# A change to a kernel

A Trainium2 kernel in raw Bass. Each change is traced through the code before it is run; then its result is given, and at the end why.

## The inputs

From the reference program:

~~~python
kernel_name = 'mk_gnn_preln_d4_gnn_r32_31e075'
~~~

The reference program's inputs, by name, type and shape:

~~~text
x: float32 [3125, 128]
src: int32 [50000]
dst: int32 [50000]
L0_gnn_W_lin: float32 [128, 128]
L0_gnn_W_agg: float32 [128, 128]
L1_gnn_W_l1: float32 [256, 128]
L1_gnn_b_l1: float32 [256]
L1_gnn_W_r1: float32 [256, 128]
L1_gnn_W_l2: float32 [256, 256]
L1_gnn_b_l2: float32 [256]
L1_gnn_W_r2: float32 [256, 256]
L1_gnn_res1_W: float32 [256, 128]
L1_gnn_res1_b: float32 [256]
L1_gnn_res2_W: float32 [256, 128]
L1_gnn_res2_b: float32 [256]
L1_gnn_fc1_W: float32 [256, 256]
L1_gnn_fc1_b: float32 [256]
L1_gnn_fc2_W: float32 [256, 256]
L1_gnn_fc2_b: float32 [256]
L1_gnn_fc3_W: float32 [128, 256]
L1_gnn_fc3_b: float32 [128]
L2_gnn_W_self: float32 [128, 128]
L2_gnn_b_self: float32 [128]
L2_gnn_W_nei: float32 [128, 128]
L2_gnn_b_nei: float32 [128]
L3_gnn_W: float32 [128, 128]
L3_gnn_W_self: float32 [128, 128]
L3_gnn_a_in: float32 [4, 64]
L3_gnn_a_out: float32 [4, 64]
L3_gnn_bias: float32 [128]
L3_gnn_ln_gamma: float32 [128]
L3_gnn_ln_beta: float32 [128]
~~~

## The kernel

This version passes the check below. Parts that the changes do not touch are left out, as marked.

~~~python
from contextlib import ExitStack
import numpy as np
import concourse.bass as bass
from concourse import mybir
F32 = mybir.dt.float32
F16 = mybir.dt.float16
BF16 = mybir.dt.bfloat16
I32 = mybir.dt.int32
ALU = mybir.AluOpType
ACT = mybir.ActivationFunctionType
AX_X = mybir.AxisListType.X
P = 128
# ... lines 13 to 18 left out
GROUP = 8
SLOTS = 2 * GROUP
LAP = 4
BANDS = 2
BW = NP_ // BANDS
BQ = 4
CELLS = TILES * BANDS
BUCKETS = (TILES, CELLS)
def chunk_bound(buckets):
    lap = LAP * GROUP
    return -(-((N_EDGES + buckets * (P - 1)) // P) // lap) * lap
CH = tuple(chunk_bound(b) for b in BUCKETS)
CHUNKS = max(CH)
ST = tuple(c // SLOTS for c in CH)
GR = tuple(c // GROUP for c in CH)
LP = tuple(c // (GROUP * LAP) for c in CH)
SB = (0, ST[0])
GB = (0, GR[0])
CB = (0, CH[0])
LB = (0, LP[0])
# ... lines 39 to 43 left out
HEADS, HD = 4, 32
H1 = 256
SC = 4 * HEADS
SPLIT = 3
ROW_ATT = D + SPLIT * HEADS
RING1 = 3
NEG_BIG = -float(2.0 ** 100)
BANK = 512
DEG_COL = NP_
LAST = BUCKETS[0] - 1
C_ID, C_TRI, C_TRII, C_IOTA, C_ONE, C_PID = 0, 128, 256, 384, 384 + CHUNKS, 384 + CHUNKS + 128
# ... lines 55 to 59 left out
W_AT = {}
# ... lines 61 to 76 left out
def gnn_kernel(nc, edges, x_in, consts, steps, weights, bias_cols, bias_rows, attn, out):
    with ExitStack() as ctx:
        def sb(name, shape, dt=F32):
            return ctx.enter_context(nc.sbuf_tensor(name, shape, dt))
        def sem(name):
            return ctx.enter_context(nc.semaphore(name))
        def dram(name, shape, dt=F32):
            return nc.dram_tensor(name, shape, dt, kind="Internal").ap()
        PS = ctx.enter_context(nc.psum_tensor("PS", [P, 8 * BANK], F32))
        cst = sb("cst", [P, C_ALL])
        ident, tri, tri_incl = cst[:, C_ID:C_ID + P], cst[:, C_TRI:C_TRI + P], cst[:, C_TRII:C_TRII + P]
        iota = cst[:, C_IOTA:C_IOTA + CHUNKS]
# ... lines 89 to 93 left out
        zeros = sb("zeros", [P, BANK], BF16)
# ... lines 95 to 109 left out
        idx = sb("idx", [P, 2, CHUNKS], I32)
        key = sb("key", [P, 2, CHUNKS])
        tile_off = sb("tile_off", [1, 2, CHUNKS], I32)
        chunk_tile = sb("chunk_tile", [P, 2, CHUNKS], F16)
        tile_sel = sb("tile_sel", [TILES, 2, CHUNKS])
        cnt = sb("cnt", [P, 6, CELLS])
        cnt_i = sb("cnt_i", [P, 2, CELLS], I32)
        col = sb("col", [CELLS, 4])
        col_i = sb("col_i", [CELLS, 2], I32)
# ... lines 119 to 122 left out
        arena = sb("arena", [P, 29600])
        def view(at, width, rows=P):
            return arena[0:rows, at:at + width]
# ... lines 126 to 131 left out
        deg_sum = view(NP_, NP_)
        def three(a):
            return [a[:, s * NP_ // 2:(s + 1) * NP_ // 2].bitcast(BF16).rearrange("p (t f) -> p t f", t=TILES)
                    for s in range(SPLIT)]
        h_flat = h[:, :, :].rearrange("p t f -> p (t f)")
        narrow = three(view(16000, SPLIT * NP_ // 2))
        wide = (three(view(19200, SPLIT * NP_ // 2)),
                [a.bitcast(BF16).rearrange("p (t f) -> p t f", t=TILES)
                 for a in (h_flat[:, 0:NP_ // 2], h_flat[:, NP_ // 2:NP_], view(16000, NP_ // 2))])
        rest2 = view(2 * NP_, 2 * NP_).rearrange("p (c n) -> p c n", c=2)
        strips = [view(24000 + s * NP_ // 2, NP_ // 2).bitcast(F16) for s in range(RING)]
# ... lines 143 to 151 stand in the diff
        back_i = view(28512, CH[0]).bitcast(I32)
        A0 = [view(g * U0 * CHUNKS // 2, U0 * CHUNKS // 2, EP).bitcast(F16).rearrange("p (j c) -> p j c", j=U0)
              for g in range(4)]
        B0 = view(3584, 16 * P, EP).bitcast(F16).rearrange("p (g j k c) -> p g j k c", g=4, j=U0, k=2)
        eq0 = view(5632, 8 * P, EP).bitcast(F16).rearrange("p (g j c) -> p g j c", g=4, j=U0)
# ... lines 157 to 167 stand in the diff
        big = view(0, 9 * EDGE[1])
        OH = view(21056, SLOTS * P).rearrange("p (s e) -> p s e", s=SLOTS)
        sT = view(23104, SLOTS * P // 2).bitcast(BF16).rearrange("p (s e) -> p s e", s=SLOTS)
        ring1 = view(24128, RING1 * GROUP * ROW_ATT).rearrange("p (b j f) -> p b j f", b=RING1, j=GROUP)
        rT = view(27488, 2 * HEADS * P, TILES).rearrange("p (d h e) -> p d h e", d=2, h=HEADS)
        score = view(28928, TILES * SC).rearrange("p (t c) -> p t c", t=TILES)
        ring2 = big[:, 0:RING2 * GROUP * ROW_ATT].rearrange("p (b j f) -> p b j f", b=RING2, j=GROUP)
        G_flat = view(18816, SLOTS * ROW_ATT)
        OH_flat = view(21056, SLOTS * P)
        def heads(at, d):
            return big[:, at * EDGE[d]:(at + 1) * EDGE[d]].rearrange("p (h k) -> p h k", h=HEADS)
        def pairs(at, d):
            return big[:, at * EDGE[d]:(at + 2) * EDGE[d]].rearrange("p (q k) -> p q k", q=2 * HEADS)
        mrb = [big[:, 0:3 * e].bitcast(BF16).rearrange("p (s q k) -> p s q k", s=SPLIT, q=2 * HEADS) for e in EDGE]
        cmax = [heads(3, d) for d in range(2)]
        mr = [pairs(4, d) for d in range(2)]
        ex_rest = [heads(4, d) for d in range(2)]
        er = [pairs(6, d) for d in range(2)]
        exb = [big[:, 6 * e:6 * e + SPLIT * e // 2].bitcast(BF16).rearrange("p (s h k) -> p s h k", s=SPLIT, h=HEADS)
               for e in EDGE]
        ex = [heads(8, d) for d in range(2)]
        sender = [view(16128, e).rearrange("p (h k) -> p h k", h=HEADS) for e in EDGE]
        reset = [view(16128 + e, e // 2).rearrange("p (a k) -> p a k", a=2) for e in EDGE]
        comb = rdeg[:, :].rearrange("p (t f) -> p t f", t=TILES)
        sE = [a[:, 0:SPLIT * e // 2].bitcast(BF16).rearrange("p (k c) -> p k c", c=SPLIT * HEADS)
# ... lines 193 to 198 stand in the diff
        order0 = dram("order0", [P * CH[0], 1], I32)
        T_att = [dram(f"T_att{d}", [NP_, ROW_ATT]) for d in range(2)]
        spill = dram("spill", [P, sum(CH) * ROW_ATT])
        dve_step, act_step, pool_step = sem("dve_step"), sem("act_step"), sem("pool_step")
        loaded_edges, loaded_consts, loaded_x = sem("loaded_edges"), sem("loaded_consts"), sem("loaded_x")
        loaded_w, loaded_b, loaded_steps = sem("loaded_w"), sem("loaded_b"), sem("loaded_steps")
        edges_again = sem("edges_again")
        zeros_ready, x_cleared = sem("zeros_ready"), sem("x_cleared")
        counts_ready, counts_summed = sem("counts_ready"), sem("counts_summed")
        chunks_ready, chunks_summed = sem("chunks_ready"), sem("chunks_summed")
        bounds_ready, tiles_summed = sem("bounds_ready"), sem("tiles_summed")
# ... lines 210 to 239 left out
        proj_summed, proj_ready = sem("proj_summed"), sem("proj_ready")
        score_summed, parts_ready = sem("score_summed"), sem("parts_ready")
        self_summed, self_ready = sem("self_summed"), sem("self_ready")
        rT_summed, rT_ready = sem("rT_summed"), sem("rT_ready")
        sT_summed, sT_ready = sem("sT_summed"), sem("sT_ready")
        masked_ready, reduced = sem("masked_ready"), sem("reduced")
        recv_summed, mr_ready, mrb_ready = sem("recv_summed"), sem("mr_ready"), sem("mrb_ready")
        scores_here, scores_brought = sem("scores_here"), sem("scores_brought")
        landed1 = [sem(f"landed1_{b}") for b in range(RING1)]
        spilled1 = [sem(f"spilled1_{b}") for b in range(RING1)]
# ... lines 250 to 255 stand in the diff
        x_final, stored = sem("x_final"), sem("stored")
        dve_link = linker(nc.vector, dve_step)
        pool_link = linker(nc.gpsimd, pool_step)
        act_link = linker(nc.scalar, act_step)
        block = ctx.enter_context(nc.Block())
        SORT = 7 * BANK
        COUNT, EARLIER, TOTAL, UPTO = SORT, SORT + CELLS, SORT + 2 * CELLS, SORT + 2 * CELLS + 1
        PROD = 4
        def place_views(d):
            m, s, pr, ev, cl, cm, ed = place_at[d]
            c = BUCKETS[d]
            return (view(m, c * EC // 2, EP).bitcast(F16), view(s, c * EC // 2, EP).bitcast(F16),
                    view(pr, PROD * EC, EP).rearrange("p (a b) -> p a b", a=PROD),
                    view(ev, 3 * EC, EP).bitcast(I32).rearrange("p (a b) -> p a b", a=3),
                    view(cl, EC // 2, EP).bitcast(F16), view(cm, CH[d], c),
                    view(ed, 2 * EC, EP).bitcast(I32).rearrange("p (a b) -> p a b", a=2))
        def place_dve(v, d):
# ... lines 273 to 280 left out
            else:
                v.tensor_scalar(ev_i[:, 0, :], src_i, 7, None, ALU.arith_shift_right)
                dve_link(v.tensor_scalar(ev_i[:, 1, :], dst_i, float(BW), None, ALU.is_ge))
                dve_link(v.scalar_tensor_tensor(cell_h, ev_i[:, 0, :], float(BANDS), ev_i[:, 1, :], ALU.mult, ALU.add))
            for t in range(c):
                last = v.tensor_scalar(m3[:, t, :], cell_h, float(t), None, ALU.is_equal)
# ... lines 287 to 295 left out
            dve_link(v.tensor_scalar(n_i, PS[0:EP, COUNT:COUNT + c], float(P - 1), float(P), ALU.add, ALU.max))
# ... lines 297 to 299 left out
            dve_link(v.tensor_scalar(col_i[0:c, 0:1], PS[0:c, TOTAL:TOTAL + 1], float(P - 1), float(P), ALU.add, ALU.max))
# ... lines 301 to 303 left out
            dve_link(v.tensor_copy(col[0:c, 1:2], PS[0:c, UPTO:UPTO + 1]))
            v.tensor_scalar(past, iota[0:c, 0:CH[d]], col[0:c, 1:2], None, ALU.is_ge).then_inc(bounds_ready, 1)
            dve_link(v.tensor_tensor_scan(upto, chunks, chunks, 0.0, ALU.add, ALU.max))
            dve_link(v.tensor_tensor(first, upto, chunks, ALU.subtract))
            dve_link(v.tensor_scalar(first, first, float(P), -1.0, ALU.mult, ALU.add))
            dve_link(v.tensor_tensor(first, first, before, ALU.add))
            v.wait_ge(tiles_summed, d_turn(d))
            cell = PS[:, SORT:SORT + CH[d]]
            if d == 0:
                v.tensor_copy(tile_off[0:1, d, 0:CH[d]], cell[0:1, :])
                dve_link(v.tensor_copy(chunk_tile[:, d, 0:CH[d]], cell))
# ... lines 315 to 322 stand in the diff
                v.memset(cell_end[:, CELLS - 1:CELLS], CH[d])
                dve_link(v.tensor_copy(chunk_tile[:, d, :], key[:, 1, :].bitcast(I32)))
            v.tensor_scalar(tile_sel[:, d, 0:CH[d]], chunk_tile[0:TILES, d, 0:CH[d]], pid[0:TILES, :], None, ALU.is_equal)
            done = prod_before(d)
            for t in range(c):
                if done + t >= PROD:
                    v.wait_ge(prod_used, done + t - PROD + 1)
                v.scalar_tensor_tensor(prod[:, t % PROD, :], s3[:, t, :], first[:, t:t + 1], m3[:, t, :],
                                       ALU.add, ALU.mult).then_inc(prod_ready, 1)
            a, b, v0, v1 = (sort_v[:, i, :] for i in range(4))
            if d == 0:
                dve_link(v.tensor_scalar(ev_i[:, 0, :], dst_i, P - 1, None, ALU.bitwise_and))
                dve_link(v.tensor_scalar(ev_i[:, 1, :], src_i, 256.0, 1.0, ALU.mult, ALU.add))
                dve_link(v.tensor_tensor(packed, ev_i[:, 0, :], ev_i[:, 1, :], ALU.add))
            else:
                dve_link(v.tensor_scalar(ev_i[:, 0, :], src_i, P - 1, None, ALU.bitwise_and))
                v.tensor_scalar(v1, ev_i[:, 0, :], 1.0, None, ALU.add)
                dve_link(v.scalar_tensor_tensor(v0, ev_i[:, 1, :], -float(BW), dst_i, ALU.mult, ALU.add))
# ... lines 341 to 344 left out
            dve_link(v.tensor_scalar(ev_i[:, 2, :], ev_i[:, 0, :], P - 1, None, ALU.bitwise_and))
            if d == 0:
                v.scalar_tensor_tensor(addr, ev_i[:, 2, :], float(CH[0]), ev_i[:, 1, :], ALU.mult, ALU.add) \
# ... lines 348 to 353 left out
        def prod_before(d):
            return CELLS * (1 - d)
# ... lines 356 to 379 left out
        def permute_dve(v):
            def group(i, g, first=False):
                if not first:
                    v.wait_ge(perm0_used, 4 * i + g - 3)
                for j in range(U0):
                    c = bass.ds((4 * i + g) * U0 + j, 1)
                    v.tensor_scalar(A0[g][:, j, :], steps_h[0:EP, 0:CH[1]], sort_v[:, 0, c], None, ALU.is_equal)
                    if j < ACT_COLS:
                        last = v.tensor_scalar(eq0[:, g, j, :], steps_h[0:EP, 0:P], sort_v[:, 1, c], None, ALU.is_equal)
                    else:
                        for k in range(2):
                            last = v.tensor_scalar(B0[:, g, j, k, :], steps_h[0:EP, 0:P], sort_v[:, 1, c],
                                                   sort_v[:, 2 + k, c], ALU.is_equal, ALU.mult)
# ... lines 393 to 399 left out
            v.tensor_scalar(key[:, 1, :], PS[:, 5 * BANK:5 * BANK + CH[1]], -1.0, None, ALU.add)
            v.tensor_scalar(dst_in, PS[:, 4 * BANK:4 * BANK + CH[1]], -1.0, None, ALU.add).then_inc(sorted_ready, 1)
        def permute_act(a):
            with a.Fori(0, LAPS0) as i:
                for g in range(4):
                    a.wait_ge(eq_ready, 4 * i + g + 1)
                    for j in range(ACT_COLS):
                        for k in range(2):
                            c = bass.ds((4 * i + g) * U0 + j, 1)
                            last = a.activation(B0[:, g, j, k, :], eq0[:, g, j, :], ACT.Copy, scale=sort_v[:, 2 + k, c])
                    last.then_inc(payload_ready, 1)
        def permute_pe(t):
            for k in (4, 5):
                clear_bank(t, k)
            with t.Fori(0, LAPS0) as i:
                for g in range(4):
                    t.wait_ge(payload_ready, 4 * i + g + 1)
                    for j in range(U0):
                        for k in range(2):
                            at = (4 + k) * BANK
                            last = add_to(t, PS[:, at:at + CH[1]], B0[:, g, j, k, :], A0[g][:, j, :])
                    last.then_inc(perm0_used, 1)
        def clear_bank(t, k, n=BANK):
            t.matmul(PS[:, k * BANK:k * BANK + n], zeros[:, 0:P], zeros[:, 0:n], start=True, stop=False,
# ... lines 424 to 427 left out
        def add_to(t, where, lhsT, rhs):
            return t.matmul(where, lhsT, rhs, start=False, stop=True, skip_group_check=True)
        def load_row(t, row, least, most):
            regs = [t.alloc_register(f"off{j}_{nc.next_id()}") for j in range(GROUP)]
            t.load(regs, row)
            return [t.snap(g, min_val=least, max_val=most) for g in regs]
        def load_tiles(t, d, c):
            return load_row(t, tile_off[0:1, d, c], 0, TILES - 1)
        def slot(s):
            return PS[:, s * BQ * BANK:(s + 1) * BQ * BANK].rearrange("p (b n) -> p b n", b=BQ)[:, :, 0:BW // BQ]
        def build_dve(v):
            def chunk(i, s, first):
                if not first:
                    v.wait_ge(chunk_done, RING_D * i + s - RING_D + 1)
                v.tensor_scalar(oh_d[s], steps_h, dst_in[:, bass.ds(RING_D * i + s, 1)], None, ALU.is_equal) \
                    .then_inc(dst_ready, 1)
            def sources(i, s, first):
# ... lines 445 to 454 stand in the diff
                for q in range(per):
                    for j in range(RING_D):
                        chunk(s * per + q, j, s == 0 and q == 0)
            with v.Fori(1, GR[1] // RING_S) as i:
                for s in range(RING_S):
                    sources(i, s, False)
                    for q in range(per):
                        for j in range(RING_D):
                            chunk((i * RING_S + s) * per + q, j, False)
        def build_pe(t):
            t.wait_ge(sorted_ready, 1)
            for k in range(2 * BQ):
                clear_bank(t, k)
            with t.Fori(0, GR[1] // RING_S) as i:
# ... lines 469 to 483 stand in the diff
            a.sem_inc(slot_free, BANDS)
            a.wait_ge(sorted_ready, 1)
            for c in range(CELLS):
                end = a.value_load(cell_end[:, c:c + 1], min_val=1, max_val=CH[1])
                a.wait_ge(chunk_done, end)
                if c >= RING_A:
                    a.wait_ge(a_written[c % RING_A], 16 * (c // RING_A))
                s = slot(c % BANDS)
                out_ = stage[c % RING_A].rearrange("p (b n) -> p b n", b=BQ)
                a.copy(out_, s).then_inc(cell_out, 1)
                a.wait_ge(cell_out, c + 1)
                a.activation(s, s, ACT.Copy, scale=0.0).then_inc(slot_free, 1)
        def build_sp(sp):
            for c in range(CELLS):
                k, b = c // BANDS, c % BANDS
                sp.wait_ge(cell_out, c + 1)
                sp.dma_start(A[k * P:(k + 1) * P, b * BW:(b + 1) * BW], stage[c % RING_A]).then_inc(a_written[c % RING_A], 16)
            for s in range(RING_A):
                sp.wait_ge(a_written[s], 16 * len(range(s, CELLS, RING_A)))
        def strips_sp(sp, n):
            for k in range(TILES):
# ... lines 505 to 514 left out
                else:
                    sp.dma_start_transpose(strips[g % RING].unsqueeze(1), A[:, c]).then_inc(strip_here[g % RING], 16)
        def halves_sp(sp):
            sp.wait_ge(strip_used, 2 * TILES)
            for n in range(BANDS * TILES):
# ... lines 520 to 524 left out
        def dense_pe(t, n, ready, aside):
            for k in range(TILES):
# ... lines 527 to 529 left out
                for s in range(SPLIT):
                    for a0 in range(0, NP_, BANK):
                        a1 = min(a0 + BANK, NP_)
# ... lines 533 to 547 left out
        def ht_act(a, n):
            for m in range(HT_BLOCKS):
                w = ht_width(m)
                a.wait_ge(hT_summed, HT_BLOCKS * n + m + 1)
                a.copy(hT[:, m * BANK:m * BANK + w], PS[:, SORT:SORT + w]).then_inc(hT_ready, 1)
# ... lines 553 to 555 left out
        def split_act(a, n):
            a.wait_ge(h_ready, n + 1)
            done = SPLIT_FROM[n]
            def hi(g):
                c0, c1 = SPLITS[g]
                a.copy(narrow[0][:, c0:c1, :], h[:, c0:c1, :]).then_inc(hi_ready, 1)
            def mid(g):
                c0, c1 = SPLITS[g]
                a.wait_ge(mid_rest, done + g + 1)
                a.copy(narrow[1][:, c0:c1, :], rest[:, c0:c1, :]).then_inc(mid_ready, 1)
# ... lines 566 to 605 left out
        def agg_first_dve(v, turn, exact_one):
            v.wait_ge(rdeg_summed, turn)
# ... lines 608 to 612 left out
            v.tensor_tensor(aggT, aggT, rdeg[:, :], ALU.mult).then_inc(agg_ready, 1)
        def sums_act(a, n, turn):
            a.wait_ge(strip_used, (n + 1) * TILES)
            a.copy(aggT, PS[:, 0:NP_]).then_inc(sums_copied, 1)
        def rdeg_pe(t, turn):
            t.wait_ge(strip_counted, TILES * turn)
            t.wait_ge(sums_copied, turn)
            for a0 in range(0, NP_, BANK):
                a1 = min(a0 + BANK, NP_)
                last = t.matmul(PS[:, a0:a1], ones, deg_sum[:, a0:a1], start=True, stop=True)
            last.then_inc(rdeg_summed, 1)
        def h1_turn_pe(t):
            for n in range(TURNS):
# ... lines 626 to 630 left out
                for k in range(4 * m, min(4 * m + 4, TILES)):
                    at = bank * BANK + (k - 4 * m) * P
                    last = t.transpose(PS[:, at:at + P], h1T[:, c, k * P:(k + 1) * P], ident)
                last.then_inc(h1_turned, 1)
        H1_HI = H1_MID = len(SPLITS)
        def h1_of(n):
# ... lines 637 to 639 left out
            bank = PS[:, n % 8 * BANK:n % 8 * BANK + w].rearrange("p (t f) -> p t f", f=P)
            left = rest2[:, c, t0 * P:t1 * P].rearrange("p (t f) -> p t f", f=P)
            return bank, left, [wide[c][s][:, t0:t1, :] for s in range(SPLIT)]
        def h1_split_act(a):
            def hi(n):
                bank, _, p = h1_of(n)
                a.wait_ge(h1_turned, n + 1)
                a.copy(p[0], bank).then_inc(hi_ready, 1)
            def mid(n):
                _, left, p = h1_of(n)
                a.wait_ge(mid_rest, H1_MID + n + 1)
                a.copy(p[1], left).then_inc(mid_ready, 1)
# ... lines 652 to 671 left out
        def wide_pe(t):
            t.wait_ge(lo_ready, H1_LO + TURNS)
            w = BW // BQ
            for n in range(BANDS * TILES):
                b, k = n // TILES, n % TILES
                t.wait_ge(half_here[n % HALVES], 16 * (n // HALVES + 1))
                for c in range(2):
                    if b and k == 0:
                        t.wait_ge(agg_ready, 2 + c + 1)
                    for s in range(SPLIT):
                        for q in range(BQ):
                            at = (c * BQ + q) * BANK
                            last = t.matmul(PS[:, at:at + w], wide[c][s][:, k, :], halves[n % HALVES][:, q * w:(q + 1) * w],
# ... lines 685 to 688 left out
        def wide_dve(v):
            for b in range(BANDS):
                v.wait_ge(half_used, (b + 1) * TILES)
                for c in range(2):
                    n = slice(b * BW, (b + 1) * BW)
                    w = BW // BQ
                    v.tensor_tensor(agg2T[:, c, n].rearrange("p (q n) -> p q n", q=BQ), slot(c),
                                    rdeg[:, n].rearrange("p (q n) -> p q n", q=BQ), ALU.mult).then_inc(agg_ready, 1)
        def bc(a, n):
            return a.unsqueeze(2).to_broadcast([P, a.shape[1], n])
        def norm_dve(v, n, relu):
            src = x if relu else h
            dve_link(v.tensor_reduce(st[:, 0, :], src[:, :, :], AX_X, ALU.add))
            dve_link(v.tensor_scalar(st[:, 0, :], st[:, 0, :], 1.0 / D, None, ALU.mult))
            dve_link(v.tensor_tensor(h[:, :, :], src[:, :, :], bc(st[:, 0, :], D), ALU.subtract))
            dve_link(v.tensor_tensor(scr, h[:, :, :], h[:, :, :], ALU.mult))
# ... lines 705 to 707 left out
            if relu:
                v.scalar_tensor_tensor(h[:, :, :], h[:, :, :], 0.0, bc(st[:, 3, :], D), ALU.max, ALU.mult) \
                    .then_inc(h_ready, 1)
            else:
                dve_link(v.tensor_tensor(h[:, :, :], h[:, :, :], bc(st[:, 3, :], D), ALU.mult))
        def first_norm(p):
# ... lines 714 to 721 left out
            pool_link(p.tensor_scalar(st[:, 0, :], st[:, 0, :], 1.0 / D, None, ALU.mult))
            pool_link(p.tensor_tensor(h[:, :, :], x[:, :, :], bc(st[:, 0, :], D), ALU.subtract))
            pool_link(p.tensor_tensor(halves, h[:, :, :], h[:, :, :], ALU.mult))
# ... lines 725 to 727 left out
            pool_link(p.tensor_tensor(h[:, :, :], h[:, :, :], bc(st[:, 3, :], D), ALU.mult))
# ... lines 729 to 748 left out
        def wt(name, c=0, width=P):
            at = W_AT[name] + c
            return W[:, at:at + width]
        def lin_pe(t, bank, terms, sem_=None):
            for ob in range(2):
                o = PS[:, (bank + ob) * BANK:(bank + ob) * BANK + BLK]
# ... lines 755 to 758 left out
        def elu_act(a, n, X, bname):
            a.wait_ge(lin_ready, n)
            for ob in range(2):
                last = a.activation(blk[:, X, 0, ob, :], PS[:, (2 * X + ob) * BANK:(2 * X + ob) * BANK + BLK], ACT.Exp,
                                    bias=bcol[:, BCOL[bname] + ob:BCOL[bname] + ob + 1])
            last.then_inc(exp_ready, 1)
        def elu_dve(v, n, X, bname, dest, res=None):
            v.wait_ge(exp_ready, n)
            e, o = blk[:, X, 0, :, :], blk[:, X, 1, :, :]
            for ob in range(2):
                last = v.tensor_scalar(o[:, ob, :], PS[:, (2 * X + ob) * BANK:(2 * X + ob) * BANK + BLK],
# ... lines 770 to 777 left out
            for ob in range(2):
                at = (4 + 2 * X + ob) * BANK
                c = BCOL[res[0]] + ob
                last = v.scalar_tensor_tensor(dest[:, ob, :], PS[:, at:at + BLK], bcol[:, c:c + 1], e[:, ob, :],
# ... lines 782 to 784 left out
        def cols(i, X):
            return bass.ds(i * (2 * BLK) + X * BLK, BLK)
# ... lines 787 to 828 left out
        def top_act(a, d):
            def bring(i, half):
                n = GB[d] + 2 * i + half
                a.wait_ge(scores_here, KEEPS * n + KEEPS)
                a.wait_ge(sT_summed, n + 1)
                a.copy(score_buf[:, half, :, :], sE[d][:, bass.ds(i * SLOTS + half * GROUP, GROUP), :]) \
                    .then_inc(scores_brought, 1)
            def take(i, half):
                a.wait_ge(sT_summed, 2 + GB[d] + 2 * i + half + 1)
                bank = PS[0:SPLIT * HEADS, (4 + 2 * half) * BANK:(5 + 2 * half) * BANK].bitcast(BF16)
                a.copy(sT[0:SPLIT * HEADS, half * GROUP:(half + 1) * GROUP, :],
# ... lines 840 to 849 left out
        def top_pe(t, d):
            def turn(i, half):
                at = (4 + 2 * half) * BANK
                t.wait_ge(scores_brought, GB[d] + 2 * i + half + 1)
                bank = PS[0:SPLIT * HEADS, at:at + BANK].bitcast(BF16)
# ... lines 855 to 857 left out
            def mask(i, half):
# ... lines 859 to 861 left out
                for j in range(GROUP):
                    s = half * GROUP + j
                    bank = (j % 4) * BANK
                    t.wait_ge(reduced, n * GROUP + j + 1)
                    t.matmul(PS[:, bank:bank + BANK], OHb[:, s, :],
                             big_id[:, :].unsqueeze(1).to_broadcast([P, HEADS, P]), start=True, stop=False,
# ... lines 868 to 873 left out
            turn(0, 0)
            with t.Fori(0, ST[d] - 1) as i:
                turn(i, 1)
                mask(i, 0)
                turn(i + 1, 0)
                mask(i, 1)
            turn(ST[d] - 1, 1)
            mask(ST[d] - 1, 0)
            mask(ST[d] - 1, 1)
            for half in range(2):
                t.wait_ge(used[half], SB[d] + 1 + ST[d])
            t.drain().then_inc(round_done, 1)
        def top_dve(v, d):
            def others(i, half):
# ... lines 888 to 894 stand in the diff
                for j in chunks:
                    v.wait_ge(masked_ready, (2 * (SB[d] + i) + half) * GROUP + j + 1)
                    bank = (j % 4) * BANK
                    v.tensor_reduce(cmax[d][:, :, bass.ds(i * SLOTS + half * GROUP + j, 1)].rearrange("p h k -> p (h k)"),
                                    PS[:, bank:bank + BANK].rearrange("p (h e) -> p h e", h=HEADS), AX_X, ALU.max) \
                        .then_inc(reduced, 1)
            first, second = range(0, GROUP // 2), range(GROUP // 2, GROUP)
            others(0, 0)
            with v.Fori(0, ST[d] - 1) as i:
                for half in range(2):
                    reduce(i, half, first)
# ... lines 906 to 911 left out
        def guard_dve(v, d):
# ... lines 913 to 917 left out
            dve_link(v.tensor_scalar(reset[d], reset[d], NEG_BIG, None, ALU.mult))
# ... lines 919 to 925 left out
            recv = PS[:, 0:4 * BANK].rearrange("p (h k) -> p h k", h=HEADS)[:, :, 0:CH[d]]
            v.tensor_copy(mr[d][:, HEADS:, :], recv)
            dve_link(v.tensor_tensor(mr[d][:, 0:HEADS, :], recv, cmax[d], ALU.add))
            v.scalar_tensor_tensor(mr[d][:, 0:HEADS, :], mr[d][:, 0:HEADS, :], 0.2, mr[d][:, 0:HEADS, :], ALU.mult, ALU.max) \
                .then_inc(mr_ready, 1)
            v.tensor_tensor(sender[d], sE[d][:, :, 0:HEADS].rearrange("p k h -> p h k"),
                            sE[d][:, :, HEADS:2 * HEADS].rearrange("p k h -> p h k"), ALU.add).then_inc(mr_ready, 1)
            v.wait_ge(mr_ready, 2 * d + 2)
            dve_link(v.tensor_tensor(sender[d], sender[d], sE[d][:, :, 2 * HEADS:].rearrange("p k h -> p h k"), ALU.add))
            for k in range(SPLIT):
                dve_link(v.tensor_copy(mrb[d][:, k, :, :], mr[d]))
                if k < SPLIT - 1:
                    dve_link(v.tensor_tensor(mr[d], mr[d], mrb[d][:, k, :, :], ALU.subtract))
            v.nop().then_inc(mrb_ready, 1)
            n0 = GB[d]
            def one_hot(i, b):
# ... lines 942 to 948 stand in the diff
                n = n0 + LAP * i + b
                v.wait_ge(er_summed, LAP + n + 1)
                c = bass.ds((i * LAP + b) * GROUP, GROUP)
                at = (4 + b % 2) * BANK
                v.tensor_reduce(er[d][:, :, c].rearrange("p q k -> p k q"),
                                PS[:, at:at + 24 * GROUP].rearrange("p (k s q) -> p k q s", s=SPLIT, q=8), AX_X,
                                ALU.add).then_inc(er_ready, 1)
            for b in range(AHEAD_OH):
                one_hot(0, b)
            with v.Fori(0, LP[d] - 1) as i:
                for b in range(LAP):
                    one_hot(i, b + AHEAD_OH)
                    take(i, b)
            for b in range(LAP):
                if b + AHEAD_OH < LAP:
                    one_hot(LP[d] - 1, b + AHEAD_OH)
                take(LP[d] - 1, b)
            v.wait_ge(er_ready, 2 + GB[d] + GR[d])
            dve_link(v.tensor_tensor(ex[d], sender[d], er[d][:, HEADS:, :], ALU.add))
            dve_link(v.scalar_tensor_tensor(ex[d], ex[d], 0.2, ex[d], ALU.mult, ALU.max))
            dve_link(v.tensor_tensor(ex[d], ex[d], er[d][:, 0:HEADS, :], ALU.subtract))
            v.tensor_scalar(ex[d], ex[d], 0.0, None, ALU.min).then_inc(arg_ready, 1)
        def guard_pe(t, d):
            t.wait_ge(reduced, 4 + CB[d] + CH[d])
            for hd in range(HEADS):
                last = t.matmul(PS[:, hd * BANK:hd * BANK + CH[d]], rT[:, d, hd, :], tile_sel[:, d, 0:CH[d]],
# ... lines 975 to 977 left out
            n0 = GB[d]
            def turn(i, b):
                n = n0 + LAP * i + b
                t.wait_ge(oh_again, n + 1)
                t.wait_ge(ohT_ready, n + 1)
                bank = PS[:, (b % LAP) * BANK:(b % LAP + 1) * BANK].bitcast(BF16)
                for j in range(GROUP):
                    last = t.transpose(bank[:, j * P:(j + 1) * P], eq[:, b % LAP, j, :], ident_b[:, :])
                last.then_inc(turned, 1)
            def take(i, b):
                n = n0 + LAP * i + b
                t.wait_ge(ohT_ready, LAP + n + 1)
                t.wait_ge(er_ready, n + 1)
                for j in range(GROUP):
                    at = (4 + b % 2) * BANK + 24 * j
                    k = bass.ds((i * LAP + b) * GROUP + j, 1)
                    last = t.matmul(PS[:, at:at + 24].rearrange("p (s q) -> p s q", s=SPLIT), ohT[:, b, j, :],
                                    mrb[d][:, :, :, k].rearrange("p s q k -> p s (q k)"), start=True, stop=True)
                last.then_inc(er_summed, 1)
            for b in range(AHEAD_T):
                turn(0, b)
            with t.Fori(0, LP[d] - 1) as i:
                for b in range(LAP):
                    turn(i, b + AHEAD_T)
                    take(i, b)
            for b in range(LAP):
                if b + AHEAD_T < LAP:
                    turn(LP[d] - 1, b + AHEAD_T)
                take(LP[d] - 1, b)
        def guard_act(a, d):
            with a.Fori(0, LP[d]) as i:
                for b in range(LAP):
                    n = GB[d] + LAP * i + b
                    a.wait_ge(turned, LAP + n + 1)
                    a.wait_ge(er_summed, n + 1)
                    bank = PS[:, b * BANK:(b + 1) * BANK].bitcast(BF16)
                    a.copy(ohT[:, b, :, :], bank.rearrange("p (j e) -> p j e", j=GROUP)).then_inc(ohT_ready, 1)
            a.wait_ge(arg_ready, d + 1)
            a.activation(ex[d], ex[d], ACT.Exp).then_inc(ex_ready, 1)
        ALL_GROUPS = sum(GR)
        def stream_pool(p):
            def gather(n, part):
# ... lines 1020 to 1027 left out
                for j in range(part * GROUP // KEEPS, (part + 1) * GROUP // KEEPS):
                    k = (n - GB[d]) * GROUP + j
                    p.indirect_dma_start(out=ring1[:, b, j, :], out_offset=None, in_=T_att[d][:, :],
                                         in_offset=bass.IndirectOffsetOnAxis(ap=idx[:, d, k:k + 1], axis=0)) \
                        .then_inc(landed1[b], 16)
            def keep(n, part):
                d, b = int(n >= GR[0]), n % RING1
                g = (n - GB[d]) * GROUP + part * GROUP // KEEPS
# ... lines 1036 to 1047 left out
        def spill_sp(sp):
            with sp.Fori(0, ALL_GROUPS // RING1) as i:
                for b in range(RING1):
                    sp.wait_ge(landed1[b], 16 * GROUP * (i + 1))
                    c = bass.ds((i * RING1 + b) * (GROUP * ROW_ATT), GROUP * ROW_ATT)
                    sp.dma_start(spill[:, c], ring1[:, b, :, :].rearrange("p j f -> p (j f)")) \
                        .then_inc(spilled1[b], 16)
        def weighted_dve(v, d):
            v.wait_ge(ex_ready, d + 1)
            rest = ex[d]
            for k in range(SPLIT):
                dve_link(v.tensor_copy(exb[d][:, k, :, :], rest))
                if k < SPLIT - 1:
                    dve_link(v.tensor_tensor(ex_rest[d], rest, exb[d][:, k, :, :], ALU.subtract))
                    rest = ex_rest[d]
            v.nop().then_inc(exb_ready, 1)
            with v.Fori(0, LP[d]) as i:
                for b in range(RING2):
                    half = b % 2
                    n = GB[d] + RING2 * i + b
# ... lines 1068 to 1085 stand in the diff
                a.wait_ge(oh_third, GB[d] + RING2 * i + b + 1)
                half = b % 2
                c = bass.ds((i * RING2 + b) * GROUP, GROUP)
                a.copy(exs[:, half, :, :].rearrange("p j (s h) -> p s h j", s=SPLIT), exb[d][:, :, :, c])
                a.copy(OHw[:, half, :, :], OH[:, half * GROUP:(half + 1) * GROUP, :]).then_inc(oh_cast, 1)
            for b in range(RING2 - 1):
                bring(0, b)
            with a.Fori(0, LP[d] - 1) as i:
                for b in range(RING2):
                    cast(i, b)
                    bring(i + 1 if b else i, (b - 1) % RING2)
            for b in range(RING2):
                cast(LP[d] - 1, b)
                if b == 0:
                    bring(LP[d] - 1, RING2 - 1)
        def weighted_pe(t, d):
            clear_psum(t)
            with t.Fori(0, LP[d]) as i:
                for b in range(RING2):
                    c = bass.ds((i * RING2 + b) * GROUP, GROUP)
                    tiles = load_tiles(t, d, c)
                    n = GB[d] + RING2 * i + b
                    t.wait_ge(scaled_ready, n + 1)
                    for j in range(GROUP):
                        s = (b % 2) * GROUP + j
                        add_to(t, PS[:, bass.ds(tiles[j] * P, P)], OH[:, s, :], ring2[:, b, j, 0:D])
                    t.wait_ge(oh_cast, n + 1)
                    for j in range(GROUP):
                        at = bass.ds(tiles[j] * (SPLIT * HEADS) + DEG_COL, SPLIT * HEADS)
                        last = add_to(t, PS[:, at], OHw[:, b % 2, j, :], exs[:, b % 2, j, :])
                    last.then_inc(weighed, 1)
            t.wait_ge(weighed, RING2 + GB[d] + GR[d])
            t.drain().then_inc(weighted_done, 1)
        def weighted_out_dve(v, d):
            v.wait_ge(weighted_done, d + 1)
            n = TILES * HEADS
            den = rden[:, 0, :]
# ... lines 1123 to 1127 left out
            dve_link(v.tensor_tensor(hv, PS[:, 0:NP_].rearrange("p (n f) -> p n f", f=HD),
                                     rden[:, 1, :].unsqueeze(2).to_broadcast([P, n, HD]), ALU.mult))
# ... lines 1130 to 1132 left out
        def _(sp):
            sp.dma_start(place_views(1)[6], edges.rearrange("k (p j) -> p k j", p=EP)).then_inc(loaded_edges, 16)
            sp.dma_start(cst[:, :], consts).then_inc(loaded_consts, 16)
            sp.dma_start(steps_h, steps).then_inc(loaded_steps, 16)
            sp.wait_ge(x_cleared, 1)
            with sp.Fori(0, TILES - 1) as i:
                sp.dma_start(x[:, bass.ds(i, 1), :].rearrange("p t f -> p (t f)"), x_in[bass.ds(i * P, P), :]) \
# ... lines 1140 to 1143 left out
            sp.dma_start(brow[:, :, :], bias_rows.unsqueeze(0).to_broadcast([P, ROWS, D])).then_inc(loaded_b, 16)
# ... lines 1145 to 1150 left out
            sp.wait_ge(half_used, BANDS * TILES)
# ... lines 1152 to 1168 left out
        def _(p):
# ... lines 1170 to 1172 left out
            pads = view(28800, CH[0]).bitcast(I32)
# ... lines 1174 to 1180 left out
            p.sem_inc(scatters_begun)
            for j in range(EC):
                p.indirect_dma_start(out=order0[:, :], out_offset=bass.IndirectOffsetOnAxis(ap=addr[:, j:j + 1], axis=0),
# ... lines 1184 to 1190 left out
        def _(v):
# ... lines 1192 to 1204 left out
            dve_link(v.tensor_scalar(big_id[:, :], ident, NEG_BIG, None, ALU.mult))
# ... lines 1206 to 1209 left out
            dve_link(v.tensor_scalar(idx[:, 1, :], idx[:, 1, :], BANDS - 1, None, ALU.bitwise_and))
            dve_link(v.scalar_tensor_tensor(idx[:, 1, :], idx[:, 1, :], float(BW), dst_in, ALU.mult, ALU.add))
            def row(a):
                return a.unsqueeze(1).to_broadcast([P, TILES, D])
# ... lines 1214 to 1222 left out
            dve_link(v.tensor_tensor(h[:, :, :], ps3, bc(st[:, 6, :], D), ALU.mult))
# ... lines 1224 to 1230 left out
            v.tensor_tensor(aggT, PS[:, 0:NP_], rdeg[:, :], ALU.mult).then_inc(agg_ready, 1)
            v.sem_inc(act_done, 2)
# ... lines 1233 to 1252 left out
            dve_link(v.tensor_copy(score[:, :, :], PS[:, 7 * BANK:7 * BANK + TILES * SC]
# ... lines 1254 to 1266 left out
            v.wait_ge(proj_summed, 1)
            v.tensor_copy(h[:, :, :], ps3).then_inc(proj_ready, 1)
            v.wait_ge(self_summed, 1)
            dve_link(v.tensor_tensor(comb, ps3, row(brow[:, ROW["L3_bias"], :]), ALU.add))
            v.nop().then_inc(self_ready, 1)
            v.wait_ge(order0_here, 16)
            k0 = idx[:, 0, 0:CH[0]]
            dve_link(v.tensor_scalar(k0, back_i, 255, None, ALU.bitwise_and))
            dve_link(v.tensor_scalar(key[:, 0, 0:CH[0]], k0, -1.0, None, ALU.add))
            v.tensor_scalar(k0, back_i, 8, None, ALU.arith_shift_right).then_inc(order0_ready, 1)
            v.wait_ge(rT_summed, 1)
# ... lines 1278 to 1283 stand in the diff
                top_dve(v, d)
                v.wait_ge(round_done, d + 1)
                guard_dve(v, d)
                weighted_dve(v, d)
                weighted_out_dve(v, d)
            dve_link(v.tensor_copy(h[:, :, :], comb))
            norm_dve(v, 4, False)
            dve_link(v.tensor_tensor(h[:, :, :], h[:, :, :], row(brow[:, ROW["gamma"], :]), ALU.mult))
            dve_link(v.tensor_tensor(h[:, :, :], h[:, :, :], row(brow[:, ROW["beta"], :]), ALU.add))
            v.tensor_tensor(x[:, :, :], x[:, :, :], h[:, :, :], ALU.add).then_inc(x_final, 1)
        @block.tensor
        def _(t):
# ... lines 1296 to 1299 left out
            t.matmul(PS[:, 6 * BANK:6 * BANK + SC], wt("L3_WT"), attn_sb[:, :], start=True, stop=True) \
# ... lines 1301 to 1307 left out
            place_sum_pe(t, 1, 0, CELLS)
# ... lines 1309 to 1311 left out
            t.wait_ge(slot_free, BANDS + CELLS)
# ... lines 1313 to 1346 left out
            t.wait_ge(agg_ready, 2 + 2 * BANDS)
# ... lines 1348 to 1353 left out
            t.wait_ge(agg_ready, 2 + 2 * BANDS + 1)
# ... lines 1355 to 1360 left out
            for k in range(TILES):
                last = t.matmul(PS[:, 7 * BANK + k * SC:7 * BANK + (k + 1) * SC], hT[:, k * P:(k + 1) * P], Wx[:, :],
# ... lines 1363 to 1368 left out
            for d in range(2):
                for hd in range(HEADS):
                    at = (d * HEADS + hd) * P
                    last = t.transpose(PS[0:TILES, at:at + P], score[:, :, 8 * d + HEADS + hd], ident)
            last.then_inc(rT_summed, 1)
            t.wait_ge(rT_ready, 1)
            for half in range(2):
                t.sem_inc(used[half], 1)
            t.sem_inc(sT_summed, 2)
            t.sem_inc(turned, LAP)
            t.sem_inc(er_summed, LAP)
            t.sem_inc(weighed, RING2)
# ... lines 1381 to 1387 left out
        def _(a):
            a.wait_ge(wx_summed, 1)
            a.copy(Wx[:, :], PS[:, 6 * BANK:6 * BANK + SC]).then_inc(wx_ready, 1)
# ... lines 1391 to 1418 left out
            a.copy(hT[:, :], PS[:, 0:NP_]).then_inc(hT_ready, 1)
            a.wait_ge(rT_ready, 1)
            a.sem_inc(ohT_ready, LAP)
# ... lines 1422 to 1426 left out
def pack_consts():
# ... lines 1428 to 1431 left out
    c[:, C_IOTA:C_IOTA + CHUNKS] = np.arange(CHUNKS)
# ... lines 1433 to 1449 left out
def pack_bias_cols(g):
    names = {"b_l1": "b_l1", "b_l2": "b_l2", "res1": "res1_b", "res2": "res2_b", "fc1": "fc1_b", "fc2": "fc2_b"}
    c = np.zeros((P, B_ALL), np.float32)
    for n, at in BCOL.items():
        c[:, at:at + 2] = g("L1_gnn_" + names[n]).reshape(2, P).T
    return c
def pack_attn(g):
    c = np.zeros((P, SC), np.float32)
    for d, name in enumerate(("L3_gnn_a_in", "L3_gnn_a_out")):
        for role in range(2):
            for hd in range(HEADS):
                c[hd * HD:(hd + 1) * HD, d * 8 + role * HEADS + hd] = g(name)[hd, role * HD:(role + 1) * HD]
# ... lines 1462 to 1479 left out
~~~

## The check

Each version is built for the chip and then run in the instruction-level simulator with its race detector on. The run must end, and the outputs must be finite and agree with the reference within bounds. A version can fail by a data race, a semaphore race, a deadlock, NaN or inf, wrong values, a read of memory that it has not written, or a refusal by the build. The simulator fills memory that was never written with NaN and refuses most reads of bytes that still belong to an earlier tile.

## Change 1, to the kernel above

~~~diff
--- before.py
+++ after.py
@@ -143,9 +143,8 @@
         halves = [view(24000 + s * BW // 2, BW // 2).bitcast(F16) for s in range(HALVES)]
         place_at = ((0, 5000, 10000, 20800, 22000, 22200, 22648), (0, 10000, 20000, 21600, 22800, 24800, 25248))
         steps_h = view(26400, BW // 2).bitcast(F16)
-        tabs = view(27200, 2 * CHUNKS + CELLS, 1).bitcast(I32)
-        cell_next, cell_slot = tabs[:, 0:CHUNKS], tabs[:, CHUNKS:2 * CHUNKS]
-        cell_end = tabs[:, 2 * CHUNKS:2 * CHUNKS + CELLS]
+        tabs = view(27200, CHUNKS + CELLS, 1).bitcast(I32)
+        cell_turn, cell_end = tabs[:, 0:CHUNKS], tabs[:, CHUNKS:CHUNKS + CELLS]
         sort_v = view(23200, 4 * EC, EP).rearrange("p (a b) -> p a b", a=4)
         addr = view(28800, EC, EP).bitcast(I32)
         packed = view(28800 + EC, EC, EP).bitcast(I32)
@@ -157,11 +156,11 @@
         dst_in = view(6656, CH[1])
         RING_D, RING_S, RING_A = 4, 2, 4
         oh_d = [view(7200 + s * BW // 2, BW // 2).bitcast(F16) for s in range(RING_D)]
-        oh_s = [view(10400 + s * GROUP * P // 2, GROUP * P // 2).bitcast(F16).rearrange("p (j c) -> p j c", j=GROUP)
+        oh_s = [view(10400 + s * GROUP * P // 2, GROUP * P // 2).bitcast(F16).rearrange("p (c j) -> p c j", j=GROUP)
                 for s in range(RING_S)]
         stage = [view(11424 + s * BW // 2, BW // 2).bitcast(F16) for s in range(RING_A)]
-        apart = [view(14624 + s * GROUP * P // 2, GROUP * P // 2).bitcast(F16).rearrange("p (j c) -> p j c", j=GROUP)
-                 for s in range(RING_S)]
+        iota_8 = view(14624, GROUP * P // 2).bitcast(F16).rearrange("p (c j) -> p c j", j=GROUP)
+        key_h = view(14624 + GROUP * P // 2, CHUNKS // 2).bitcast(F16)
         blk = view(20800, 8 * BLK).rearrange("p (x o c n) -> p x o c n", x=2, o=2, c=2)
         EDGE = [HEADS * c for c in CH]
         RING2 = LAP
@@ -193,6 +192,8 @@
               for a, e in ((h[:, :, :].rearrange("p t f -> p (t f)"), EDGE[0]), (W, EDGE[1]))]
         OHb = OH[:, :, :].bitcast(BF16)[:, :, 0:P]
         eq = OH_flat.bitcast(BF16).rearrange("p (g j e) -> p g j e", g=LAP, j=GROUP)
+        steps_at = PS[:, 7 * BANK:7 * BANK + P]
+        ex_at = PS[:, 7 * BANK + P:7 * BANK + P + RING2 * GROUP * HEADS].rearrange("p (b k h) -> p b k h", b=RING2, h=HEADS)
         OHw = G_flat[:, 0:GROUP * P].bitcast(BF16).rearrange("p (g j e) -> p g j e", g=2, j=GROUP)
         ohT = G_flat[:, 0:LAP * GROUP * P // 2].bitcast(BF16).rearrange("p (g j e) -> p g j e", g=LAP, j=GROUP)
         A = dram("A", [NP_, NP_], F16)
@@ -250,6 +251,7 @@
         oh_again, turned, ohT_ready = sem("oh_again"), sem("turned"), sem("ohT_ready")
         er_summed, er_ready = sem("er_summed"), sem("er_ready")
         arg_ready, ex_ready, exb_ready = sem("arg_ready"), sem("ex_ready"), sem("exb_ready")
+        ex_here = sem("ex_here")
         back = [sem(f"back{i}") for i in range(RING2)]
         oh_third, oh_cast, scaled_ready = sem("oh_third"), sem("oh_cast"), sem("scaled_ready")
         weighed, weighted_done, den_ready = sem("weighed"), sem("weighted_done"), sem("den_ready")
@@ -315,8 +317,9 @@
             else:
                 cell_i = idx[:, 1, :]
                 dve_link(v.tensor_copy(cell_i, cell))
-                v.tensor_scalar(cell_next, cell_i[0:1, :], 1.0, None, ALU.add)
-                v.tensor_scalar(cell_slot, cell_i[0:1, :], BANDS - 1, None, ALU.bitwise_and)
+                dve_link(v.tensor_scalar(cell_turn, cell_i[0:1, :], BANDS - 1, None, ALU.bitwise_and))
+                dve_link(v.scalar_tensor_tensor(cell_turn, cell_turn, float(BQ * BANK), cell_i[0:1, :], ALU.mult, ALU.add))
+                v.tensor_scalar(cell_turn, cell_turn, 1.0, None, ALU.add)
                 v.tensor_copy(cell_end, upto[0:1, :])
                 v.tensor_scalar(tile_off[0:1, d, :], cell_i[0:1, :], 1, None, ALU.arith_shift_right)
                 dve_link(v.tensor_scalar(key[:, 1, :].bitcast(I32), cell_i, 1, None, ALU.arith_shift_right))
@@ -445,10 +448,11 @@
                 if not first:
                     v.wait_ge(chunk_done, (RING_S * i + s - RING_S + 1) * GROUP)
                 c = bass.ds((RING_S * i + s) * GROUP, GROUP)
-                v.tensor_tensor(oh_s[s], iota[:, 0:P].unsqueeze(1).to_broadcast([P, GROUP, P]),
-                                key[:, 1, c].unsqueeze(2).to_broadcast([P, GROUP, P]), ALU.is_equal) \
+                v.tensor_tensor(oh_s[s], iota_8, key_h[:, c].unsqueeze(1).to_broadcast([P, P, GROUP]), ALU.is_equal) \
                     .then_inc(src_ready, 1)
             v.wait_ge(sorted_ready, 1)
+            v.tensor_copy(iota_8, steps_h[:, 0:P].unsqueeze(2).to_broadcast([P, P, GROUP]))
+            dve_link(v.tensor_copy(key_h, key[:, 1, :]))
             per = GROUP // RING_D
             for s in range(RING_S):
                 sources(0, s, True)
@@ -469,15 +473,14 @@
                 for s in range(RING_S):
                     g = RING_S * i + s
                     c = bass.ds(g * GROUP, GROUP)
-                    turn = load_row(t, cell_next[:, c], 1, CELLS)
-                    at = load_row(t, cell_slot[:, c], 0, BANDS - 1)
+                    turn = load_row(t, cell_turn[:, c], 1, BQ * BANK * (BANDS - 1) + CELLS)
                     t.wait_ge(src_ready, g + 1)
                     for j in range(GROUP):
                         t.wait_ge(slot_free, turn[j] & 63)
                         t.wait_ge(dst_ready, g * GROUP + j + 1)
                         for b in range(BQ):
                             w = BW // BQ
-                            last = add_to(t, PS[:, bass.ds(at[j] * (BQ * BANK) + b * BANK, w)], oh_s[s][:, j, :],
+                            last = add_to(t, PS[:, bass.ds((turn[j] & (BQ * BANK)) + b * BANK, w)], oh_s[s][:, :, j],
                                           oh_d[j % RING_D][:, b * w:(b + 1) * w])
                         last.then_inc(chunk_done, 1)
         def build_act(a):
@@ -888,7 +891,7 @@
                 v.wait_ge(used[half], SB[d] + 1 + i)
                 c = bass.ds(i * SLOTS + half * GROUP, GROUP)
                 v.tensor_tensor(OHb[:, half * GROUP:(half + 1) * GROUP, :],
-                                iota[:, 0:P].unsqueeze(1).to_broadcast([P, GROUP, P]),
+                                steps_at.unsqueeze(1).to_broadcast([P, GROUP, P]),
                                 key[:, d, c].unsqueeze(2).to_broadcast([P, GROUP, P]), ALU.not_equal) \
                     .then_inc(oh_ready, 1)
             def reduce(i, half, chunks):
@@ -942,7 +945,7 @@
                 n = n0 + LAP * i + b
                 v.wait_ge(turned, n + 1)
                 c = bass.ds((i * LAP + b) * GROUP, GROUP)
-                v.tensor_tensor(eq[:, b % LAP, :, :], iota[:, 0:P].unsqueeze(1).to_broadcast([P, GROUP, P]),
+                v.tensor_tensor(eq[:, b % LAP, :, :], steps_at.unsqueeze(1).to_broadcast([P, GROUP, P]),
                                 key[:, d, c].unsqueeze(2).to_broadcast([P, GROUP, P]), ALU.is_equal) \
                     .then_inc(oh_again, 1)
             def take(i, b):
@@ -1068,18 +1071,21 @@
                     v.wait_ge(weighed, n + RING2 - 1)
                     c = bass.ds((i * RING2 + b) * GROUP, GROUP)
                     v.tensor_tensor(OH[:, half * GROUP:(half + 1) * GROUP, :],
-                                    iota[:, 0:P].unsqueeze(1).to_broadcast([P, GROUP, P]),
+                                    steps_at.unsqueeze(1).to_broadcast([P, GROUP, P]),
                                     key[:, d, c].unsqueeze(2).to_broadcast([P, GROUP, P]), ALU.is_equal) \
                         .then_inc(oh_third, 1)
                     v.wait_ge(back[b], 16 * (LB[d] + i + 1))
+                    v.wait_ge(ex_here, n + 1)
                     g = ring2[:, b, :, 0:D].rearrange("p j (h f) -> p j h f", h=HEADS)
-                    v.tensor_tensor(g, g, ex[d][:, :, c].rearrange("p h k -> p k h").unsqueeze(3)
-                                    .to_broadcast([P, GROUP, HEADS, HD]), ALU.mult).then_inc(scaled_ready, 1)
+                    v.tensor_tensor(g, g, ex_at[:, b, :, :].unsqueeze(3).to_broadcast([P, GROUP, HEADS, HD]), ALU.mult) \
+                        .then_inc(scaled_ready, 1)
         def weighted_act(a, d):
             for b in range(RING1):
                 a.wait_ge(spilled1[b], 16 * len(range(b, GB[d] + GR[d], RING1)))
             def bring(i, b):
                 a.wait_ge(weighed, GB[d] + RING2 * i + b + 1)
+                k = bass.ds((i * RING2 + b) * GROUP, GROUP)
+                a.copy(ex_at[:, b, :, :], ex[d][:, :, k].rearrange("p h k -> p k h")).then_inc(ex_here, 1)
                 c = bass.ds((GB[d] + i * RING2 + b) * (GROUP * ROW_ATT), GROUP * ROW_ATT)
                 a.dma_start(ring2[:, b, :, :].rearrange("p j f -> p (j f)"), spill[:, c]).then_inc(back[b], 16)
             def cast(i, b):
@@ -1278,6 +1284,7 @@
             v.tensor_copy(rT[:, :, :, :],
                           PS[0:TILES, 0:2 * HEADS * P].rearrange("p (d h e) -> p d h e", d=2, h=HEADS)) \
                 .then_inc(rT_ready, 1)
+            dve_link(v.tensor_copy(steps_at, iota[:, 0:P]))
             v.sem_inc(reduced, 4)
             v.sem_inc(er_ready, 2)
             for d in range(2):
~~~

### Trace

1. The diff, hunk by hunk.
 - `tabs` shrinks to CHUNKS + CELLS words, and `cell_turn` replaces `cell_next` and `cell_slot`.
 - `oh_s` becomes "p (c j)". `apart` gives way to `iota_8` and `key_h`.
 - `steps_at` and `ex_at` are new views in PSUM bank 7, and `ex_here` is a new semaphore.
 - `place_dve` packs slot and turn into one integer. `sources` compares F16 operands, after two new setup copies.
 - `build_pe` loads one register row and uses `turn[j] & (BQ * BANK)` and `oh_s[s][:, :, j]`.
 - Three one-hot compares (`others`, `one_hot`, `weighted_dve`) read `steps_at` in place of `iota`.
 - The weighting multiply waits on `ex_here` and reads `ex_at`. The ACT `bring` gains a copy from `ex` to `ex_at`.
 - The vector block writes `steps_at` after `rT_ready`.

2. Sizes. Four `oh_d` buffers fill 10400 - 7200 = 3200 words, so BW//2 = 800, BW = 1600, NP_ = 3200, TILES = 25 and CELLS = 50.
 - `ex_at` has 4*8*4 = 128 columns. Bank 7 therefore holds `steps_at` in columns 0..127 and `ex_at` in columns 128..255.

3. Does the packed integer decode?
 - `cell_turn` = (cell & 1)*2048 + cell + 1. Cell 0 gives 1, cell 25 gives 2048 + 26 = 2074, cell 49 gives 2048 + 50 = 2098.
 - `& 63` returns 1, 26, 50, because 2048 & 63 = 0. `& 2048` returns 0, 2048, 2048.
 - The declared maximum 2048*1 + 50 = 2098 matches. The farthest column is 2048 + 3*512 + 400 = 3984, below 4096.
 - The dependent steps are joined by `dve_link`, and fp32 holds these integers exactly. This closes.

4. Do `iota_8` and `key_h` fit, and are they written before use?
 - `iota_8` takes words 14624..15135 and `key_h` starts at 15136. `apart` reached 15648, leaving 512 words. CH[1] columns fit one bank, at most 512, so a table of that width needs 256 words.
 - `steps_h` ends at 26400 + 800 = 27200, where `tabs` begins.
 - Both copies follow `v.wait_ge(sorted_ready, 1)`. The second is linked and follows the first on the strict FIFO Vector queue, so `sources(0, 0, True)` finds both.
 - Values are small integers, exact in F16. The shapes [P, 128, 8] agree, and PE reads column j at step 8, as written. This closes.

5. Who else uses bank 7 once `steps_at` is written?
 - The top stage uses banks 0..3 and 4 + 2*half, which is 4 and 6. The guard uses banks 0..3 and 4, 5.
 - Weighting uses columns 0..3199 plus DEG_COL 3200 + 25*12 = 3500, below 3584 where bank 7 starts.
 - The body of `clear_psum` is left out, so whether it touches bank 7 is not settled by the printed lines.
 - The write is linked before any later Vector read. Each compare has one PSUM tensor input, within the VectorE limit.

6. Is `ex_at` slot b overwritten before it is used up?
 - `weighed` starts at RING2 = 4. `bring` for group n waits for n + 1, which means group n - 4 is summed. PE's sum follows `scaled_ready` for that group, so the multiply has finished reading.
 - The multiply for n waits `ex_here` at n + 1, and ACT raises it once per bring in group order: 0, 1, 2, then 3 after cast 0, and so on. The counts agree, and d = 1 continues from GB[1]. This closes.

7. Who orders the new read of `ex` in `bring`?
 - The writer is `a.activation(ex[d], ex[d], ACT.Exp).then_inc(ex_ready, 1)`, the last ACT instruction of `guard_act`.
 - The reader is `a.copy(ex_at[:, b, :, :], ex[d][:, :, k]...)`, on the same engine. Formerly `ex` was read by DVE, behind `v.wait_ge(ex_ready, d + 1)`.
 - `weighted_act` waits on `spilled1`, which depends on gathers and DMA stores, not on the Exp. `bring(0, 0)` for d = 0 then waits `weighed` >= 1, which the initial 4 already satisfies. Likewise b = 1 and b = 2 need 2 and 3.
 - No printed ACT wait on `ex_ready` lies between. Lines 1422 to 1426, the call site, are left out.
 - ACT is a strict FIFO, but issue order is not completion. The Trainium skill (VectorE page) reports a same-engine read-after-write going stale without a semaphore, and a ScalarE accumulator output read stale as the next op's `scale`. The kernel's `act_link` shows that ACT dependences are linked where they exist.
 - So the first copy reads `ex` with nothing shown to order it behind the Exp. This is a read-after-write race.

8. Can ACT and DVE meet in bank 7?
 - In the steady loop ACT does `cast(i, b)`, then brings group b + 3, waiting `weighed` >= b + 4.
 - DVE's compare for group b + 1 waits `weighed` >= (b + 1) + RING2 - 1 = b + 4.
 - With b = 5, both wait for 9, so the same increment by group 4 releases both. ACT then writes columns of bank 7 while DVE reads `steps_at` in bank 7 for 1024 elements per partition.
 - Does any line hold one behind the other? The cast before the bring waits only for compare b, not b + 1. `ex_here` gates the multiply, not the compare. The multiply of group b also reads bank 7 with nothing holding ACT's write of b + 3 away from it.
 - The Trainium skill (PSUM page) states that ScalarE and VectorE accesses to one bank and quadrant at once collide even at disjoint columns, with wrong reads and dropped writes. All four quadrants are shared here.
 - At the start, `bring(0, 0..2)` also runs beside the first compare, which waits for only 3 of the 4 initial counts.

9. Remaining places. `ex_here` has only ACT as incrementer and its waits rise monotonically, so no semaphore race. No cycle arises: `bring` of group 3 needs 4, met from the start, after cast 0, which needs only compare 0.

10. Weighing. The build arithmetic and the layout hold. Two faults remain, both in the weighting stage: ACT reads `ex` straight after its own Exp with no printed wait, and ACT writes bank 7 while DVE reads it, both released by one semaphore value. The first is met earliest and on every schedule; the second repeats in each lap. Both are unordered accesses, so a data race is the forecast. The doubt lies in the unseen call site and in the body of `clear_psum`.

Verdict before the run: it fails with a data race (chance of passing: 12 in 100).

### Result

The version failed with a data race.

~~~text
RaceCondition: Single-core race (core 0)
READ(arena) without proper synchronization with prior op WRITE(arena) which is Activation instruction #995, but this READ is only synchronized with Activation instructions through #994.
Prior Instruction I-15745 : ACT Activation wait:S[arg_ready]>=1 out=[dt.float32@arena_set+13312:[[29600, 128], [1, 1664]]] in=[dt.float32@arena_set+13312:[[29600, 128], [1, 1664]], 0, 1, 0] func=ActivationFunctionType.Exp  update:S[ex_ready]++1
Current Instruction I-15750 : ACT TensorCopy wait:S[weighed]>=1 out=[dt.float32@PS_set+3712:[[4096, 128], [1, 32]]] in=[dt.float32@arena_set+13312:[[29600, 128], [1, 8], [416, 4]]]  update:S[ex_here]++1
~~~

## Trying a fix

Step 7 found this fault: the WRITE is Activation #995, I-15745, the Exp updating `ex_ready`; the READ is I-15750, the new `ex_at` copy in `bring`, whose `weighed` >= 1 does not order it. ACT needs a wait for `ex_ready` at d + 1 before its first `bring`.

~~~diff
--- before.py
+++ after.py
@@ -1081,4 +1081,5 @@
                         .then_inc(scaled_ready, 1)
         def weighted_act(a, d):
+            a.wait_ge(ex_ready, d + 1)
             for b in range(RING1):
                 a.wait_ge(spilled1[b], 16 * len(range(b, GB[d] + GR[d], RING1)))
~~~

One wait at the head of `weighted_act` orders every copy of `ex[d]` behind that round's Exp. ACT issued the Exp earlier, and it depends only on `arg_ready`, so no cycle arises; the count is d + 1, as on the Vector side. What remains is the sharing of bank 7 that step 8 describes, which a check by bytes would let through, and the unprinted body of `clear_psum`, which might reach bank 7. Chance of passing: 77 in 100.

The patched version failed with a data race.

~~~text
PsumBankConflict: PSUM bank conflict (core 0): DVE READ(PS) and the earlier Activation WRITE(PS) both use PSUM bank 7, partitions 0-31, and nothing orders them: the earlier instruction is Activation instruction #1000 and engine DVE is only synchronized with Activation instructions through #995. Two engines may not access one 2048-byte PSUM bank within the same 32-partition quadrant at the same time, reads included and whether or not their bytes overlap (here partitions 0-127 on Activation and 0-127 on DVE): the bank is one single-ported RAM per partition and the hardware does not arbitrate. On trn2 the NEFF runs to completion and NRT reports TRAINIUM_NC_ERROR_TYPE_PSUM_COLLISION (NRT_EXEC_COMPLETED_WITH_ERR, code 1004), a colliding read can return corrupted data and a colliding Activation or DVE write is mostly dropped; measured for every pairing of a PE write, an Activation read or write and a DVE read or write in one block, clean across quadrants and across banks. Order the two with a semaphore wait, or put them on different banks. (neuron-cc's scheduler fences such pairs, in a pas
~~~

### A second try, on top of the first

The first fault is gone, and the one of step 8, which it hid, now shows. DVE reads bank 7, synchronized with Activation only through #995, the Exp of the first message; the earlier WRITE, Activation #1000, is likely one of the copies to `ex_at` in the opening `bring` calls. The first compare waits for `weighed` >= 3, met from the start, and so reads `steps_at` with no wait on that copy; the end of the message is cut. `ex_here` gates only the multiply. Later the copy for group b + 3 meets the compare or multiply near group b + 1. A repair must keep ACT out of the bank that every compare and multiply reads. Banks 0 to 6 hold sums, so Vector has to fill `ex_at` itself, with `ex_here` ordering copy before multiply.

~~~diff
--- before.py
+++ after.py
@@ -1075,4 +1075,5 @@
                                     key[:, d, c].unsqueeze(2).to_broadcast([P, GROUP, P]), ALU.is_equal) \
                         .then_inc(oh_third, 1)
+                    v.tensor_copy(ex_at[:, b, :, :], ex[d][:, :, c].rearrange("p h k -> p k h")).then_inc(ex_here, 1)
                     v.wait_ge(back[b], 16 * (LB[d] + i + 1))
                     v.wait_ge(ex_here, n + 1)
@@ -1081,11 +1082,8 @@
                         .then_inc(scaled_ready, 1)
         def weighted_act(a, d):
-            a.wait_ge(ex_ready, d + 1)
             for b in range(RING1):
                 a.wait_ge(spilled1[b], 16 * len(range(b, GB[d] + GR[d], RING1)))
             def bring(i, b):
                 a.wait_ge(weighed, GB[d] + RING2 * i + b + 1)
-                k = bass.ds((i * RING2 + b) * GROUP, GROUP)
-                a.copy(ex_at[:, b, :, :], ex[d][:, :, k].rearrange("p h k -> p k h")).then_inc(ex_here, 1)
                 c = bass.ds((GB[d] + i * RING2 + b) * (GROUP * ROW_ATT), GROUP * ROW_ATT)
                 a.dma_start(ring2[:, b, :, :].rearrange("p j f -> p (j f)"), spill[:, c]).then_inc(back[b], 16)
~~~

In the weighting stage only Vector then touches bank 7 in the printed lines. Its copy follows the wait for `ex_ready` at the head of `weighted_dve`, and `ex_here` reaches n + 1 once per group on its own queue, so the multiply reads fresh values. Slot b was last read four groups earlier, behind `weighed`. The ACT wait of the first try has no reader left and goes. The remaining doubt is a `clear_psum` that reaches bank 7. Chance of passing: 86 in 100.

The patched version passed the check.

The run confirms both faults gone for the checker; the patched version was not run on a chip. The patch cures them: Vector copies behind `ex_ready`, and ACT leaves bank 7. It gives up ACT's part of the copying. The second cause's "must keep ACT out" and "Vector has to fill" overstate: the message also allows "Order the two with a semaphore wait".

## Why change 1 failed

The rule that decides the first fault is the message's: a read on the writer's own engine still needs the writer's completion. The VectorE page agrees that engine order alone does not make such a read safe. In the passing kernel no ACT instruction among the printed ones read `ex` after the Exp; DVE did, behind `v.wait_ge(ex_ready, d + 1)`.

On a chip this pair is unclear. The pages measured stale same-engine reads on DVE, and for a ScalarE accumulator output, not for two plain ACT instructions; this copy's last element is 3*416 + 7 = 1255 of 1664.

The second fault goes by bank and quadrant, not by bytes: ACT wrote columns that the compare does not read. The message as printed gives no listing of the two instructions; that the reader is the first compare is inferred from the waits, since the multiply would have waited for `ex_here`. By the PSUM page such accesses collide if they overlap, and give wrong data. Before the change, these compares took their table from `iota` in SBUF and the multiply read `ex` in the arena, so neither met ACT in bank 7.

The trace in hindsight. Step 7 decided the first fault, and step 8 the second: its last point, that the opening `bring` calls run beside a first compare waiting for only 3 of the 4 initial counts, fits the bank conflict of the second run. Recounted: 3712 = 7*512 + 128 matches step 2's placing of `ex_at`, and 1664 = 4*416 gives CH[0] = 416, within one bank as step 4 assumed for CH[1].

Step 7 rested on the unseen call site; the message settles that no wait on the Exp ordered the copy there. Step 5's doubt over `clear_psum` is eased, for the checker only: the patched version keeps `steps_at` in bank 7 and passes.

To carry over. When a read moves to another engine, list the waits that engine has itself met; being queued behind the writer on the same engine is not the writer's completion, as `ex_ready` shows here. When a view moves to PSUM, list every engine that uses its bank in the same 32-partition quadrants, whatever the columns, and find what orders each pair.
